# A change to a kernel

A Trainium2 kernel in raw Bass. Each change is traced through the code before it is run; then its result is given, and at the end why.

## The inputs

From the reference program:

~~~python
kernel_name = 'mk_recurrent_d1_jaxref_r4_da2846'
_drawn_inputs = setup_inputs
def setup_inputs(seed: int=0):
    np.random.seed(seed)
    _w = jnp.asarray
    def _L0_attn_setup():
        import jax, jax.numpy as jnp
        import numpy as np
        D_IN = 512
        D_OUT = 512
        NUM_HEADS = 16
        HEAD_DIM = D_OUT // NUM_HEADS
        BLOCK_SIZE = 512
        BATCH = 4
        key = jax.random.key(seed)
        k_x, k_q, k_k, k_v, k_o = jax.random.split(key, 5)
        scale = 1.0 / np.sqrt(D_IN)
        return {'x': jax.random.normal(k_x, (BATCH, BLOCK_SIZE, D_IN), dtype=jnp.float32), 'Wq': jax.random.normal(k_q, (D_OUT, D_IN), dtype=jnp.float32) * scale, 'Wk': jax.random.normal(k_k, (D_OUT, D_IN), dtype=jnp.float32) * scale, 'Wv': jax.random.normal(k_v, (D_OUT, D_IN), dtype=jnp.float32) * scale, 'Wo': jax.random.normal(k_o, (D_OUT, D_OUT), dtype=jnp.float32) * scale}
    _L0_attn_in = _L0_attn_setup()
    def _L0_ffn_setup():
        import jax, jax.numpy as jnp
        import numpy as np
        B, S, D, H = (4, 512, 512, 2048)
        def fwht(x):
            orig_shape = x.shape
            n = orig_shape[-1]
            x = x.reshape(-1, n)
            h = 1
            while h < n:
                xb = x.reshape(-1, n // (2 * h), 2, h)
                a = xb[:, :, 0, :]
                b = xb[:, :, 1, :]
                x = jnp.stack([a + b, a - b], axis=2).reshape(-1, n)
                h *= 2
            scale = jnp.asarray(1.0 / np.sqrt(n), dtype=x.dtype)
            return (x * scale).reshape(orig_shape)
        key = jax.random.key(seed)
        kx, k1, k2, k3 = jax.random.split(key, 4)
        x = jax.random.normal(kx, (B, S, D), dtype=jnp.float32)
        W1 = jax.random.normal(k1, (H, D), dtype=jnp.float32) * (1.0 / np.sqrt(D))
        W2 = jax.random.normal(k2, (D, H), dtype=jnp.float32) * (1.0 / np.sqrt(H))
        W3 = jax.random.normal(k3, (H, D), dtype=jnp.float32) * (1.0 / np.sqrt(D))
        return {'x': x, 'W1': W1, 'W2': W2, 'W3': W3}
    _L0_ffn_in = _L0_ffn_setup()
    _d = {'L0_attn_x': _L0_attn_in['x'], 'L0_attn_Wq': _L0_attn_in['Wq'], 'L0_attn_Wk': _L0_attn_in['Wk'], 'L0_attn_Wv': _L0_attn_in['Wv'], 'L0_attn_Wo': _L0_attn_in['Wo'], 'L0_ffn_W1': _L0_ffn_in['W1'], 'L0_ffn_W2': _L0_ffn_in['W2'], 'L0_ffn_W3': _L0_ffn_in['W3']}
    _x0 = _d['L0_attn_x']
    _d['L0_attn_x'] = jax.random.normal(jax.random.fold_in(jax.random.key(seed), 1), (2, 1024, 512), dtype=_x0.dtype)
    del _x0
    return _d
def setup_inputs(seed=0):
    import zlib
    import numpy as np
    out = dict(_drawn_inputs(seed))
    spreads = {}
    factors = {}
    for name, (base, spread) in spreads.items():
        noise = np.random.default_rng([zlib.crc32(name.encode()), seed]).standard_normal(out[name].shape)
        drawn = base * np.exp(spread * noise) if base else spread * noise
        out[name] = jnp.asarray(drawn.astype(out[name].dtype))
    for name, factor in factors.items():
        out[name] = (out[name] * factor).astype(out[name].dtype)
    return out
~~~

## The kernel

This version passes the check below. Parts that the changes do not touch are left out, as marked.

~~~python
import concourse.bass as bass
from concourse import mybir
from contextlib import ExitStack
import itertools
F32 = mybir.dt.float32
F32R = mybir.dt.float32r
F16 = mybir.dt.float16
BF16 = mybir.dt.bfloat16
ALU = mybir.AluOpType
ACT = mybir.ActivationFunctionType
AX = mybir.AxisListType
P = 128
B, S, D = 2, 1024, 512
HID = 2048
NH, DH = 16, 32
KT = D // P
# ... lines 17 to 59 left out
SCALE_AT, HIGH_AT = [1, 2], [2, 3]
# ... lines 61 to 67 left out
GROUPS = 4
# ... lines 69 to 74 left out
X16_ORDER = [t for g in sorted(X16_AFTER) for t in X16_AFTER[g]]
SCAN_AFTER = {10: (1,), 13: (2, 3)}
SQUARES_AFTER = {8: (0,), 13: (1,)}
SQUARES_OF_V = {4: (2,), 5: (3,)}
SCAN_FIRST, SCAN_GROUP = 4, 2
SPLIT_WK_AFTER, ROOT_AFTER = 1, 2
BUSY_FIRST, BUSY_LAST = 42, 6
STATS_AT = [(0, 1), (1, 1)]
NORM_AT = [(1, 0), (2, 0)]
FFN_ALL = NH * GROUPS * GMM
def ffn_upto(g):
    even, last = SLOTS - NS, SLOTS + 2
    if g < even:
        return FFN_PRE + (g + 1) // NS * GROUPS * GMM + sum(FFN_SHARE[:(g + 1) % NS])
    done = FFN_PRE + even * GROUPS * GMM // NS
    return min(FFN_ALL, done + (FFN_ALL - done) * (g + 1 - even) // (last + 1 - even))
def ffn_slot(i):
    return next(g for g in range(-1, SLOTS + DRAIN) if ffn_upto(g) > i)
# ... lines 93 to 98 stand in the diff
    with ctx:
        def sb(name, shape, dt, stack=ctx):
            return stack.enter_context(nc.sbuf_tensor(name, shape, dt))
        def bank(name, banks=1):
            return ctx.enter_context(nc.psum_tensor(name, [P, banks, W], F32))
        def sem(name):
            return ctx.enter_context(nc.semaphore(name))
        ident = sb("ident", [P, P], F32)
        had_r = sb("had_r", [P, P], F32R)
        v_scale = sb("v_scale", [P, D], F32)
        v_unscale = sb("v_unscale", [P, KT], F32)
        causal = sb("causal", [P, S], BF16)
        ident_b = sb("ident_b", [P, P], BF16)
        with ExitStack() as r:
            wv_raw = sb("wv_raw", [P, KT, D], F32, r)
            wht_mid = sb("wht_mid", [P, JT, P], F32, r)
        ctx_nat = sb("ctx_nat", [P, NT, D], F32)
        w13 = sb("w13", [P, 2, D], F32)
# ... lines 117 to 132 left out
        wv_hi = sb("wv_hi", [P, KT, D], F16)
        wv_lo = sb("wv_lo", [P, KT, D], F16)
# ... lines 135 to 139 left out
        with ExitStack() as r:
            qk_st16 = [sb(f"qk16_st{i}", [P, 2, 2 * S], F16, r) for i in (1, 2)]
        wo_hi = sb("wo_hi", [P, KT, D], F32R)
        wo_lo = sb("wo_lo", [P, KT, D], F32R)
        with ExitStack() as r:
# ... lines 145 to 148 left out
            p_hi = [sb(f"p_hi{s}", [P, widths[s]], F16, r) for s in range(NS)]
            p_lo = [sb(f"p_lo{s}", [P, widths[s]], F16, r) for s in range(NS)]
            squares = sb("squares", [P, 2 * D], F16, r)
            sb("room_after_p", [P, 4 * KT * S - 2 * sum(widths) - 2 * D], F16, r)
            w13_hi0 = sb("w13_hi0", [P, 2, D], F16, r)
            w13_lo0 = sb("w13_lo0", [P, 2, D], F16, r)
            mx = [sb(f"mx{i}", [P, NT], F32, r) for i in range(2)]
            with ExitStack() as q:
                m16_hi = sb("m16_hi", [NT, 2 * P], F16, q)[:, 0:P]
                m16_lo = sb("m16_lo", [NT, 2 * P], F16, q)[:, 0:P]
# ... lines 159 to 161 left out
            with ExitStack() as q:
                qk16_lo3 = sb("qk16_lo3", [P, 2 * W], F16, q)
# ... lines 164 to 167 left out
            x16_hi = sb("x16_hi", [P, KT, S], F16, r)
            x16_lo = sb("x16_lo", [P, KT, S], F16, r)
            vparts = sb("vparts", [P, NT, NH, VC], F16, r)
            with ExitStack() as q:
                qk16_hi = [sb(f"qk16_hi{i}", [P, 2 * W], F16, q)[:, 0:W] for i in range(NB)]
                qk16_lo = [t[:, 0:W] for t in (*(sb(f"qk16_lo{i}", [P, 2 * W], F16, q) for i in range(NB - 1)), qk16_lo3)]
# ... lines 174 to 177 left out
            w13_hi = [w13_hi0, sb("w13_hi1", [P, 2, D], F16, r)]
            w13_lo = [w13_lo0, sb("w13_lo1", [P, 2, D], F16, r)]
# ... lines 180 to 184 left out
            with ExitStack() as q:
                qk_st16.insert(0, sb("qk16_st0", [P, 2, 2 * S], F16, q))
# ... lines 187 to 189 left out
        g_hi = [sb("g_hi0", [P, JT // 2, D], F16)]
        sb("room_after_g_hi0", [P, JT // 2, D], F16)
        g_lo = [sb("g_lo0", [P, JT // 2, D], F16)]
        sb("room_after_g_lo0", [P, JT // 2, D], F16)
        ct_hi = [sb(f"ct_hi{i}", [P, KT, P], F32R) for i in range(2)]
        ct_lo = [sb(f"ct_lo{i}", [P, KT, P], F32R) for i in range(2)]
        g_hi.append(sb("g_hi1", [P, JT // 2, D], F16))
        sb("room_after_g_hi1", [P, JT // 2, D], F16)
        g_lo.append(sb("g_lo1", [P, JT // 2, D], F16))
        sb("room_after_g_lo1", [P, JT // 2 * D - 2 * P], F16)
        h_hi = [sb(f"h_hi{i}", [P, JT // 2, P], F16) for i in range(2)]
        w2_hi = [sb(f"w2_hi{i}", [P, D], F32R)[:] for i in range(2)]
        w2_lo = [sb(f"w2_lo{i}", [P, D], F32R)[:] for i in range(2)]
        h_lo = [sb(f"h_lo{i}", [P, JT // 2, P], F16) for i in range(2)]
# ... lines 204 to 216 left out
        split_hi, split_lo = sem("split_hi"), sem("split_lo")
# ... lines 218 to 220 left out
            sem(n) for n in ("xn_done", "xt_ps", "xt_hi_done", "xt_lo_done"))
        proj_ps, proj_hi_done, proj_lo_done = (sem(n) for n in ("proj_ps", "proj_hi_done", "proj_lo_done"))
        wv_in, wv_abs, bound_ps, v_scale_step, unscale_ps, unscale_done = (
            sem(n) for n in ("wv_in", "wv_abs", "bound_ps", "v_scale_step", "unscale_ps", "unscale_done"))
        wv_scaled, wv_hi_done, wv_lo_done = sem("wv_scaled"), sem("wv_hi_done"), sem("wv_lo_done")
        wo_in, wo_hi_done, wo_lo_done = sem("wo_in"), sem("wo_hi_done"), sem("wo_lo_done")
        qk_stored = [sem(f"qk_stored{i}") for i in range(NB)]
        wht_loaded = [sem(f"wht_loaded{i}") for i in range(2)]
        wht_step, wht_stored = sem("wht_step"), sem("wht_stored")
        ones_ready, ssq_ready = sem("ones_ready"), sem("ssq_ready")
        stack_in = [sem(f"stack_in{i}") for i in range(3)]
        max_ps, max_done, mt_ps, m_hi_done, m_lo_done, m_in = (
            sem(n) for n in ("max_ps", "max_done", "mt_ps", "m_hi_done", "m_lo_done", "m_in"))
        scores_ps, exp_done, mask_done, p_hi_done, p_lo_done, pv_done = (
            sem(n) for n in ("scores_ps", "exp_done", "mask_done", "p_hi_done", "p_lo_done", "pv_done"))
        max_begun, mask_begun = sem("max_begun"), sem("mask_begun")
        o_copied, rden_done, sum_done, ctx_done = (
            sem(n) for n in ("o_copied", "rden_done", "sum_done", "ctx_done"))
# ... lines 239 to 244 stand in the diff
            sem(n) for n in ("ct_ps", "ct_hi_done", "ct_lo_done", "attn_ps", "attn_done"))
        w2_sum, w2_sum_ps, g_scale_step = sem("w2_sum"), sem("w2_sum_ps"), sem("g_scale_step")
        wqk_sum, wqk_sum_ps, qk_scale_step = sem("wqk_sum"), sem("wqk_sum_ps"), sem("qk_scale_step")
        had_ready, w2_hi_done, w2_lo_done = sem("had_ready"), sem("w2_hi_done"), sem("w2_lo_done")
        had_ps, g_hi_done, g_lo_done, g_stored = (
            sem(n) for n in ("had_ps", "g_hi_done", "g_lo_done", "g_stored"))
        g_in = [sem(f"g_in{i}") for i in range(2)]
        h_hi_done = [sem(f"h_hi_done{i}") for i in range(2)]
        h_lo_done = [sem(f"h_lo_done{i}") for i in range(2)]
        h_used = [sem(f"h_used{i}") for i in range(2)]
        silu_t, silu_s = sem("silu_t"), sem("silu_s")
        silu_a = [sem(f"silu_a{i}") for i in range(2)]
        x_again = [sem(f"x_again{i}") for i in range(2)]
        y_done = [sem(f"y_done{i}") for i in range(2)]
        y_stored = [sem(f"y_stored{i}") for i in range(2)]
        block = ctx.enter_context(nc.Block())
        NQ = 2 * KT
        def split_no(b, i):
            return b * NQ + i
        raw = [*stage, w13[:, 0, :], w13[:, 1, :]]
        def weights_loaded(b, i):
            return (b * len(range(i % 5, NQ, 5)) + i // 5 + 1) * 16
# ... lines 267 to 269 left out
        def after(e, s, count):
            if count > 0:
                e.wait_ge(s, count)
# ... lines 273 to 296 left out
        def scan_tile(t):
            if t < SCAN_FIRST:
                return (w13[:], stages[:, 0:2, :], wv_raw[:, 0:2, :], wv_raw[:, 2:4, :])[t]
# ... lines 300 to 302 left out
        def scale_steps(t):
            return 5 * next(n + 1 for n, tiles in enumerate(scan_groups) if t in tiles)
# ... lines 305 to 327 left out
        def load_stack(sp, n):
            for part, of in enumerate((slice(0, 3, 2), slice(0, 4, 3), slice(1, 3))):
                rows, heads = slice(part * DH, (part + 1) * DH), slice(n % NH * DH, (n % NH + 1) * DH)
# ... lines 331 to 345 left out
        for j in range(1, NH):
            for r, at in enumerate(max_slots(j)):
# ... lines 348 to 354 left out
        WO_PLAN = {SLOTS - NS + at: kt for kt, at in enumerate(WO_AT)}
        GROUP_PLAN = {}
        for j in range(NH):
            for c in range(NC):
                for m in range(2):
                    GROUP_PLAN.setdefault(ffn_slot((j * GROUPS + 2 * c + m + 1) * GMM - 1), []).append((j, c, m))
        @block.sync
        def _(sp):
            begin_at_one(sp, *y_stored)
            def load_weight(b, i):
                if i >= 5:
                    sp.wait_ge(split_lo, split_no(b, i) - 4)
# ... lines 367 to 393 left out
            def project(b):
                for i in range(5 if b == 0 else NQ - 1, NQ):
                    load_weight(b, i)
                if b > 0:
                    sp.wait_ge(silu_s, b * NT)
                sp.dma_start(wv_raw[:], wv.rearrange("(k p) d -> p k d", p=P)).then_inc(wv_in, 16)
                if b == 0:
                    load_slab(1)
                for g, (c, m, o) in enumerate(QK_GROUPS):
                    sp.wait_ge(proj_lo_done, b * NG + g + 1)
                    for part in range(2):
                        if b == 0:
                            sp.dma_start(qk_parts[2 * m + part, o * P:(o + 1) * P, c * W:(c + 1) * W].bitcast(F32),
                                         (qk_hi, qk_lo)[part][g % NB][:].bitcast(F32)).then_inc(qk_stored[g % NB], 16)
                        else:
                            sp.dma_start(qk_parts16[2 * m + part, o * P:(o + 1) * P, c * W:(c + 1) * W],
                                         (qk16_hi, qk16_lo)[part][g % NB][:]).then_inc(qk_stored[g % NB], 16)
                    if b == 0 and g in SLABS:
                        step, slab = SLABS[g]
                        step(slab)
                    if b == 0:
# ... lines 415 to 421 stand in the diff
                        if b > 0:
                            for i in range(2):
                                sp.wait_ge(y_stored[i], 1 + b * (NT // 2) * 16)
                        load_stack(sp, b * NH)
# ... lines 426 to 432 stand in the diff
                    sp.wait_ge(w13_sum, t)
                elif t == 1:
                    sp.wait_ge(split_lo, NQ)
                elif t == 2:
                    sp.wait_ge(wv_lo_done, KT)
# ... lines 438 to 447 stand in the diff
                    for row, part in ((STACK, m_hi), (STACK + 1, m_lo)):
                        sp.dma_start(q_st[0][n % 3][row:row + 1, :].rearrange("o (t p) -> o t p", p=P).bitcast(F32),
                                     part[:].bitcast(F32)).then_inc(m_in, 16)
                else:
                    for row, part in ((STACK, m16_hi), (STACK + 1, m16_lo)):
                        sp.dma_start(q_st[1][n % NH % 3][row:row + 1, :].rearrange("o (t p) -> o t p", p=P), part[:]
                                     ).then_inc(m_in, 16)
            def heads(b):
                n0 = b * NH
                for j in range(NH):
                    n = n0 + j
                    if j + 2 < NH:
                        after(sp, scores_ps, n * NS)
# ... lines 461 to 467 stand in the diff
                        store_slab(2)
# ... lines 469 to 475 stand in the diff
                                 ).then_inc(wo_in, 16)
                sp.wait_ge(p_lo_done, (n0 + NH) * NS)
                if b == 0:
                    sp.wait_ge(wht_stored, D // P * 16)
                    for a in range(3):
                        load_w2b(a)
                    sp.wait_ge(wo_lo_done, (b + 1) * KT)
                    for a in range(3, 5):
                        load_w2b(a)
            def load_w2b(a):
                sp.dma_start(raw[a % 5], w2b_dram[a]).then_inc(w2_in[a % 5], 16)
            def tail(b):
                if b == 0:
                    for a in range(0, JT, 2):
                        for i in range(a + 5, min(a + 7, JT)):
                            sp.wait_ge(w2_lo_done, i - 4)
                            load_w2b(i)
                        sp.wait_ge(g_lo_done, a + 2)
                        half, at = divmod(a, JT // 2)
                        for part, src in ((0, g_hi), (1, g_lo)):
                            sp.dma_start(g_dram[part, :, a:a + 2, :], src[half][:, at:at + 2, :]
                                         ).then_inc(g_stored, 16)
                else:
                    sp.wait_ge(g_stored, JT * 16)
                    sp.wait_ge(pv_done, B * NH * NS)
                    for half in range(2):
                        for part, dst in ((0, g_hi), (1, g_lo)):
                            sp.dma_start(dst[half][:], g_dram[part, :, half * (JT // 2):(half + 1) * (JT // 2), :]
# ... lines 504 to 519 left out
                if b + 1 < B:
                    for i in range(5, NQ - 1):
# ... lines 522 to 536 left out
        def _(pool):
# ... lines 538 to 548 left out
            def slab_step(s, st, half, part):
                if s == D // P - 1:
                    src, dst = (wht_in[1], wht_in[0]) if st % 2 == 0 else (wht_in[0], wht_in[1])
                elif s == 2 and st >= 2:
                    src, dst = (wht_in[0], wht_in[1]) if st % 2 == 0 else (wht_in[1], wht_in[0])
                else:
                    src, dst = (wht_in[s % 2], wht_mid) if st % 2 == 0 else (wht_mid, wht_in[s % 2])
                h = 1 << st
                sv = src[:].rearrange("p (g two h) d -> p g two (h d)", two=2, h=h)
                dv = dst[:].rearrange("p (g two h) d -> p g two (h d)", two=2, h=h)
# ... lines 559 to 571 left out
                if n > 1:
                    at = (slice(None), slice(part * n // 2, (part + 1) * n // 2))
                    o, a, c = dv[at][:, :, half, :], sv[at][:, :, 0, :], sv[at][:, :, 1, :]
                else:
                    at = slice(part * h * P // 2, (part + 1) * h * P // 2)
                    o, a, c = dv[:, :, half, at], sv[:, :, 0, at], sv[:, :, 1, at]
                pool.tensor_tensor(o, a, c, ALU.subtract if half else ALU.add).then_inc(wht_step, 1)
            def transform_slab(s, stages=4):
                for st in range(stages):
                    for half in range(2):
                        for part in range(2):
                            slab_step(s, st, half, part)
# ... lines 584 to 589 left out
            def w13_low(n, piece):
                pool.wait_ge(w13_hi_done, 2 * n + piece // 2 + 1)
                at = (slice(None), piece // 2, slice(piece % 2 * (D // 2), (piece % 2 + 1) * (D // 2)))
                pool.wait_ge(w13_scaled, 2 * n + piece // 2 + 1)
                pool.tensor_tensor(w13_lo[n % 2][at], w13[at], w13_hi[n % 2][at], ALU.subtract
                                   ).then_inc(w13_lo_done, 1)
            def combine(n, c):
                pool.wait_ge(o_copied, n * NC + c + 1)
                pool.tensor_tensor(o_sb[c][:, :, 0:DH], o_sb[c][:, :, 0:DH], o_sb[c][:, :, DH:2 * DH], ALU.add
                                   ).then_inc(sum_done, 1)
                pool.wait_ge(rden_done, n * NC + c + 1)
                pool.wait_ge(sum_done, n * NC + c + 1)
                j = n % NH
                pool.tensor_tensor(ctx_nat[:, c * TPC:(c + 1) * TPC, j * DH:(j + 1) * DH], o_sb[c][:, :, 0:DH],
                                   rden[c][:].unsqueeze(2).broadcast_to([P, TPC, DH]), ALU.mult
                                   ).then_inc(ctx_done, 1)
            late = iter([(st, half, part) for st in range(2, 4) for half in range(2) for part in range(2)])
            def late_steps(count):
                for st, half, part in itertools.islice(late, count):
                    slab_step(2, st, half, part)
            def heads(b):
                for j in range(NH):
                    n = b * NH + j
                    for s in range(TPC):
# ... lines 614 to 620 stand in the diff
                    if n < 2:
                        late_steps(1)
                    mask(n * NS + 2 * TPC)
                    combine(n, 0)
                    for s in range(2 * TPC + 1, NS):
                        mask(n * NS + s)
                        if n < LAST_SLAB_AT - 1 and s >= NS - 2:
                            late_steps(1)
                        of = j - LAST_SLAB_AT
                        if b == 0 and 0 <= of < 8 and s >= NS - 2:
                            slab_step(D // P - 1, of // 2, of % 2, s - NS + 2)
                combine(b * NH + NH - 1, 1)
            for b in range(B):
                if b > 0:
                    pool.wait_ge(h_used[1], 1 + b * NT)
                pool.memset(vparts[:, :, :, 2 * DH:VN], 1.0).then_inc(ones_ready, 1)
                if b == 0:
                    pool.memset(ones_r[:].bitcast(F32), 1.0).then_inc(ones_ready, 1)
                    pool.memset(w13_ssq[:], 0.0).then_inc(ssq_ready, 1)
                    pool.memset(w2_ssq[:], 0.0).then_inc(ssq_ready, 1)
                    pool.memset(qk_ssq[:], 0.0).then_inc(ssq_ready, 1)
# ... lines 642 to 650 stand in the diff
        @block.scalar
        def _(act):
            def split_weight(b, i):
                act.wait_ge(weight_in[i % 5], weights_loaded(b, i))
                act.activation(w_hi[i // KT][:, i % KT, :], raw[i % 5], ACT.Copy).then_inc(split_hi, 1)
            def split_wv(b, kt):
                act.wait_ge(wv_scaled, b * KT + kt + 1)
                act.activation(wv_hi[:, kt, :], wv_raw[:, kt, :], ACT.Copy, scale=WV_TOP).then_inc(wv_hi_done, 1)
            def root(b, half):
                c = slice(half * TPC, (half + 1) * TPC)
                act.wait_ge(var_done, 2 * b + half + 1)
                act.activation(std[:, c], var[:, c], ACT.Sqrt).then_inc(sqrt_done, 1)
            def xt(b, t):
                act.wait_ge(xt_ps, b * NT + t + 1)
                if b > 0 and t == 0:
                    act.wait_ge(h_used[0], 1 + b * NT)
                act.activation(xt_hi[:, :, t * P:(t + 1) * P], xt_bank(t).rearrange("p (k c) -> p k c", k=KT),
                               ACT.Copy).then_inc(xt_hi_done, 1)
# ... lines 669 to 672 left out
            def project(b):
# ... lines 674 to 691 left out
                for g in range(NQK):
# ... lines 693 to 697 left out
                        root(b, 1)
                    for t in XT_AFTER.get(g, ()):
                        xt(b, t)
                    if g - 1 in WV_AT:
                        for kt in WV_AT[g - 1]:
                            split_wv(b, kt)
                    for t in X16_AFTER.get(g, ()):
                        x16(b, t)
                    if b == 0:
                        for t in SQUARES_AFTER.get(g, ()):
                            w13_squares(t)
                        for slab, piece in W2_SQUARES.get(g, ()):
                            w2_squares(slab, piece)
                if b == 0:
                    act.wait_ge(had_in, 16)
                    act.activation(had_r[:], had[:], ACT.Copy).then_inc(had_ready, 1)
                for t in range(NT):
                    g = NQK + t
# ... lines 716 to 726 stand in the diff
                        for slab, piece in W2_SQUARES_OF_V.get(t, ()):
                            w2_squares(slab, piece)
                        if t in QK_SQUARES_OF_V:
                            for piece in range(2):
                                wqk_squares(QK_SQUARES_OF_V[t], piece)
                    if t == MT_BEFORE - 1:
                        maxima_hi(b * NH)
            def wqk_squares(m, piece):
                act.wait_ge(ssq_ready, 3)
                after(act, wqk_sum, 2 * m + piece)
                act.activation(squares[:], w_hi[m][:, 2 * piece:2 * piece + 2, :].rearrange("p k d -> p (k d)").bitcast(F32),
# ... lines 738 to 745 stand in the diff
                c, k = STEPS[q % NS]
                need, end = score_cols(c, k)
                start = score_start(q // NS, need, end)
                act.wait_ge(scores_ps, q + 1)
                after(act, p_lo_done, q - NE + 1)
                act.activation(expd[q % NE][:, 0:end - need], SB[q % 2][:, 0, need - start:end - start],
                               ACT.Exp, scale=1.0 if q < NH * NS else qk_back[:, 0:1]).then_inc(exp_done, 1)
            def probs_hi(q):
                n, s = divmod(q, NS)
                need, end = score_cols(*STEPS[s])
                act.wait_ge(exp_done, q + 1)
                if diagonal(s) is not None:
                    act.wait_ge(mask_done, masks_before(n, s) + 1)
                after(act, pv_done, q - NS + 1)
                act.activation(p_hi[s][:], expd[q % NE][:, 0:end - need], ACT.Copy
                               ).then_inc(p_hi_done, 1)
            def copy_o(n, c):
                act.wait_ge(pv_done, n * NS + (NS if c else TPC))
                after(act, ctx_done, (n - 1) * NC + c + 1)
                act.activation(o_sb[c][:], O[:, 0, 0:TPC * VN].rearrange("p (t v) -> p t v", v=VN), ACT.Copy
                               ).then_inc(o_copied, 1)
            def tanh(n, c):
                act.wait_ge(ffn_ps, n * GROUPS + 2 * c + 1)
# ... lines 769 to 772 left out
                after(act, w13_scale_step, scale_steps(n) if n < NH else 0)
                act.activation(hidden_part(n, c), F[0][:], ACT.Tanh, scale=w13_half[:, n % NH:n % NH + 1]).then_inc(tanh_done, 1)
            def w13_squares(n):
                if n == 0:
                    act.wait_ge(w13_in, 16)
# ... lines 778 to 780 left out
                act.activation(scan_tile(n) if n else w13_hi[0][:], scan_tile(n), ACT.Square,
                               accum_out=w13_ssq[:, n:n + 1]).then_inc(w13_sum, 1)
            def w2_squares(slab, piece):
                column = w2_squares_done(slab - 1) + piece
                act.wait_ge(ssq_ready, 2)
                if slab == 0 and piece == 0:
                    act.wait_ge(x16_lo_done, x16_no(0, 5))
                if column:
                    act.wait_ge(w2_sum, column)
                if slab < 3:
                    act.wait_ge(wht_step, (slab + 1) * 16)
                else:
                    act.wait_ge(wht_loaded[1], 32)
                v = wht_in[slab % 2][:].rearrange("p a d -> p (a d)")
                if slab < 2:
                    act.activation(SB[1][:, 0, :], v[:, piece * W:(piece + 1) * W], ACT.Square,
                                   accum_out=w2_ssq[:, column:column + 1]).then_inc(w2_sum, 1)
                else:
                    act.activation(squares[:], v[:, piece * 2 * D:(piece + 1) * 2 * D], ACT.Square,
                                   scale=1.0 if slab == 2 else 4.0,
# ... lines 801 to 806 stand in the diff
                act.wait_ge(mt_ps, n + 1)
                if n - 1 in SUM_PLAN:
                    act.wait_ge(w13_sum_ps, SUM_PLAN[n - 1] + 1)
                if n - 1 == W2_SUM_AT:
                    act.wait_ge(w2_sum_ps, 1)
                if n - 1 == W2_SUM_AT:
                    act.wait_ge(wqk_sum_ps, 1)
                after(act, m_in, n * 32)
                if n < NH:
                    act.activation(m_hi[:], X[0:NT, 0, 0:P], ACT.Copy, scale=-1.0).then_inc(m_hi_done, 1)
                else:
                    act.activation(m16_hi[:], X[0:NT, 0, 0:P], ACT.Copy, scale=-1.0 / M_TOP).then_inc(m_hi_done, 1)
            def heads(b):
                n0 = b * NH
                act.preload_act_table(ACT.Exp)
                act.wait_ge(split_lo, split_no(b, NQ))
                for i in range(NB):
                    act.wait_ge(qk_stored[i], (b + 1) * (NQK // NB) * QK_STORES)
                for g in range(SLOTS + DRAIN):
                    j, s = divmod(g, NS)
                    if s == COPY_AT[0] and j < NH:
                        copy_o(n0 + j, 0)
                    if s == COPY_AT[1] and j > 0:
                        copy_o(n0 + j - 1, 1)
                    if g < SLOTS:
                        exp(n0 * NS + g)
                    if 1 <= g <= SLOTS:
                        probs_hi(n0 * NS + g - 1)
                    for jf, c, m in GROUP_PLAN.get(g - 1, []):
                        if m == 0:
                            tanh(n0 + jf, c)
                    if b == 0 and s == SQUARES_AT and j + SCAN_FIRST < NH:
                        w13_squares(j + SCAN_FIRST)
# ... lines 840 to 848 stand in the diff
                    if 0 <= g - SLOTS - CT_AT - 1 < 2:
                        ct_high(b, g - SLOTS - CT_AT - 1)
            def ct_high(b, t):
                act.wait_ge(ct_ps, b * NT + t + 1)
                if t >= 2:
                    act.wait_ge(attn_ps, b * NT + t - 1)
                act.activation(ct_hi[t % 2][:], ct_bank(t).rearrange("p (k c) -> p k c", k=KT),
                               ACT.Copy).then_inc(ct_hi_done, 1)
            def tail(b):
                def hidden_hi(t, halves=(0, 1)):
                    for i in halves:
                        act.wait_ge(h_used[i], 1 + t + b * NT)
                        act.activation(h_hi[i][:], hidden[:, i * (JT // 2):(i + 1) * (JT // 2), bass.ds(t * P, P)],
                                       ACT.Copy).then_inc(h_hi_done[i], 1)
                def w2_high(a):
                    act.wait_ge(w2_in[a % 5], (a // 5 + 1) * 16)
                    if a >= 2:
                        act.wait_ge(had_ps, a - 1)
# ... lines 867 to 918 left out
        def _(dve):
            begin_at_one(dve, *silu_a)
            def split_weight(b, i):
                dve.wait_ge(split_hi, split_no(b, i) + 1)
                hi, lo = w_hi[i // KT], w_lo[i // KT]
                dve.tensor_tensor(lo[:, i % KT, :], raw[i % 5], hi[:, i % KT, :].bitcast(F32),
                                  ALU.subtract).then_inc(split_lo, 1)
# ... lines 926 to 952 left out
            def statistics(b, half):
                for t in range(half * TPC, (half + 1) * TPC):
                    for i, (first, _) in enumerate(X_PARTS):
# ... lines 956 to 988 left out
            def scale_of_w13(n):
# ... lines 990 to 992 left out
                dve.tensor_scalar(power, w13_sum_bank(n).bitcast(mybir.dt.int32), 1, 0x7F800000,
                                  ALU.logical_shift_right, ALU.bitwise_and).then_inc(w13_scale_step, 1)
                dve.wait_ge(w13_scale_step, 5 * n + 1)
                dve.tensor_scalar(scale, power, 0x7F800000, 0, ALU.bitwise_xor, ALU.bitwise_or
                                  ).then_inc(w13_scale_step, 1)
                dve.tensor_scalar(w13_half[at], w13_pow[at], 2.0 ** 49 / X_TOP, None, ALU.mult
                                  ).then_inc(w13_scale_step, 1)
                dve.scalar_tensor_tensor(w13_unscale[at], w13_pow[at], 2.0 ** 100 / X_TOP ** 2, w13_pow[at], ALU.mult,
                                         ALU.mult).then_inc(w13_scale_step, 1)
                dve.wait_ge(w13_scale_step, 5 * n + 2)
                dve.tensor_scalar(w13_scale[at], w13_scale[at], 2.0 ** -51, 2.0 ** 76, ALU.mult, ALU.min
                                  ).then_inc(w13_scale_step, 1)
            def scale_of_g():
# ... lines 1006 to 1008 left out
                dve.wait_ge(w13_scale_step, scale_steps(JT - 1))
# ... lines 1010 to 1139 left out
            def split_wo(b, kt):
# ... lines 1141 to 1143 left out
                dve.tensor_scalar(wo_hi[:, kt, :], w13[:, kt % 2, :], v_unscale[:, kt:kt + 1], None, ALU.mult
                                  ).then_inc(wo_hi_done, 1)
                dve.wait_ge(wo_hi_done, b * KT + kt + 1)
                dve.scalar_tensor_tensor(wo_lo[:, kt, :], w13[:, kt % 2, :], v_unscale[:, kt:kt + 1],
                                         wo_hi[:, kt, :].bitcast(F32), ALU.mult, ALU.subtract
                                         ).then_inc(wo_lo_done, 1)
# ... lines 1150 to 1156 left out
            def hide(n, c):
                dve.wait_ge(gate_done, n * NC + c + 1)
                dve.wait_ge(ffn_ps, n * GROUPS + 2 * c + 2)
                dve.scalar_tensor_tensor(hidden_part(n, c), hidden_part(n, c), H_BACK, F[1][:], ALU.mult, ALU.mult
                                         ).then_inc(hidden_done, 1)
            def heads(b):
                n0 = b * NH
                for g in range(SLOTS + DRAIN):
                    j, s = divmod(g, NS)
                    for jm, r in MAX_PLAN.get(g - 1, []):
                        maxima(n0 + jm, r)
                    if 1 <= g <= SLOTS:
                        probs_lo(n0 * NS + g - 1)
                    if s == COPY_AT[0] and j < NH:
                        denominators(n0 + j, 0)
                    if s == COPY_AT[1] and j > 0:
                        denominators(n0 + j - 1, 1)
                    for jf, c, m in GROUP_PLAN.get(g - 1, []):
                        if m == 0:
                            gate(n0 + jf, c)
                        else:
                            hide(n0 + jf, c)
                    if g - 1 in WO_PLAN:
                        split_wo(b, WO_PLAN[g - 1])
                    if g - 1 in MT_PLAN:
                        maxima_lo(n0 + MT_PLAN[g - 1])
# ... lines 1183 to 1262 left out
        def _(pe):
# ... lines 1264 to 1279 left out
            def project(b):
                def first_groups():
                    def products(g, p):
                        r = QK_GROUPS[g][2]
                        w, v = (w_hi, w_hi, w_lo)[p][0], (xt_hi, xt_lo, xt_hi)[p]
                        for kt in range(KT):
                            if g == 0 and p == 0:
                                pe.wait_ge(split_hi, split_no(b, kt) + 1)
                            if g == 0 and p == 2:
                                pe.wait_ge(split_lo, split_no(b, kt) + 1)
# ... lines 1290 to 1302 left out
                def group(g):
# ... lines 1304 to 1308 left out
                    if g < NQK:
                        c, m, r = QK_GROUPS[g]
                        pe.wait_ge(xt_lo_done, b * NT + (c + 1) * TPC)
                        pe.wait_ge(split_lo, split_no(b, (m + 1) * KT))
# ... lines 1313 to 1380 left out
            def maxima(n, r):
# ... lines 1382 to 1384 left out
                if r == 1:
                    after(pe, m_lo_done, n)
                else:
                    after(pe, max_done, n * NT + r - 1)
                if r == 1 and n == 0:
                    pe.wait_ge(w13_scale_step, 1)
                if r == 1 and n - 2 in SUM_PLAN:
                    pe.wait_ge(w13_scale_step, 5 * SUM_PLAN[n - 2] + 1)
# ... lines 1393 to 1406 left out
            def scores(q):
# ... lines 1408 to 1413 left out
                after(pe, exp_done, q - 1)
                pe.matmul(SB[q % 2][:, 0, 0:end - start], k_st[n // NH][n % NH % 3][0:STACK + 2, k * P:(k + 1) * P],
                          q_st[n // NH][n % NH % 3][0:STACK + 2, start:end], start=True, stop=True).then_inc(scores_ps, 1)
            def context(q):
# ... lines 1418 to 1420 left out
                if s == 0 and n % NH == 0:
                    pe.wait_ge(proj_lo_done, (n // NH + 1) * NG)
                if k == 0:
                    after(pe, o_copied, n * NC + c)
                pe.wait_ge(p_lo_done, q + 1)
                v = vparts[:, k, n % NH, 0:VN]
                for t in range(need // P, end // P):
                    at = t * P - need
                    first = (t - c * TPC) * VN
                    pe.matmul(O[:, 0, first:first + VN], p_hi[s][:, at:at + P], v, start=k == 0 and t == c * TPC, stop=False,
                              skip_group_check=True)
                    mm = pe.matmul(O[:, 0, first + DH:first + VN], p_lo[s][:, at:at + P], v[:, DH:VN], start=False,
                                   stop=t == k,
                                   skip_group_check=True)
                mm.then_inc(pv_done, 1)
            def ffn(n, first, end):
                for i in range(first, end):
                    g, k = divmod(i, GMM)
# ... lines 1439 to 1445 stand in the diff
                        after(pe, hidden_done if m else gate_done, n * NC + c)
                    w = (w13_hi, w13_hi, w13_lo)[p][n % 2][:, m, kt * P:(kt + 1) * P]
                    v = (x16_hi, x16_lo, x16_hi)[p][:, kt, c * W:(c + 1) * W]
                    mm = pe.matmul(F[m][:, 0, :], w, v, start=k == 0, stop=k == GMM - 1)
                    if k == GMM - 1:
                        mm.then_inc(ffn_ps, 1)
            def heads(b):
                n0 = b * NH
                pe.wait_ge(ones_ready, 4 * (b + 1) + 1)
                pe.wait_ge(proj_lo_done, (b + 1) * NG - 2)
                def some_ffn(at, upto):
                    while at < upto:
                        j, i = divmod(at, GROUPS * GMM)
                        end = min(GROUPS * GMM, i + upto - at)
                        ffn(n0 + j, i, end)
                        at += end - i
                for g in range(SLOTS + DRAIN):
                    if g < SLOTS - 2 and g % 2 == 0:
                        scores(n0 * NS + g)
                        scores(n0 * NS + g + 1)
                    elif SLOTS - 2 <= g < SLOTS:
                        scores(n0 * NS + g)
# ... lines 1468 to 1470 left out
                    for jm, r in MAX_PLAN.get(g, []):
                        maxima(n0 + jm, r)
                    for first, end in CTX_PLAN.get(g, []):
                        for q in range(first, end):
                            context(n0 * NS + q)
                    if g in MT_PLAN:
                        transpose_maxima(n0 + MT_PLAN[g])
# ... lines 1478 to 1482 left out
                    if g == SLOTS + CT_AT:
                        pe.wait_ge(ctx_done, (n0 + NH - 1) * NC + 1)
                        pe.wait_ge(max_done, (n0 + NH) * NT)
                        pe.wait_ge(m_lo_done, n0 + NH)
# ... lines 1487 to 1499 left out
            def tail(b):
# ... lines 1501 to 1511 left out
                def attention_out(t):
                    if t == 0:
                        pe.wait_ge(wo_lo_done, (b + 1) * KT)
# ... lines 1515 to 1565 left out
def kernel(L0_attn_x, L0_attn_Wq, L0_attn_Wk, L0_attn_Wv, L0_attn_Wo, L0_ffn_W1, L0_ffn_W2, L0_ffn_W3):
# ... lines 1567 to 1575 left out
    arrays = {
# ... lines 1577 to 1581 left out
        "w1w3": np.ascontiguousarray(np.stack([tiles(L0_ffn_W1), tiles(L0_ffn_W3)], axis=2)),
# ... lines 1583 to 1586 left out
    args = [nc.dram_tensor(n, a.shape, mybir.dt.from_np(a.dtype), kind="ExternalInput").ap()
            for n, a in arrays.items()]
    out = nc.dram_tensor("out", (B, S, D), F32, kind="ExternalOutput").ap()
# ... lines 1590 to 1592 left out
~~~

## The check

Each version is built for the chip and then run in the instruction-level simulator with its race detector on. The run must end, and the outputs must be finite and agree with the reference within bounds. A version can fail by a data race, a semaphore race, a deadlock, NaN or inf, wrong values, a read of memory that it has not written, or a refusal by the build. The simulator fills memory that was never written with NaN and refuses most reads of bytes that still belong to an earlier tile.

## Change 1, to the kernel above

~~~diff
--- before.py
+++ after.py
@@ -93,6 +93,7 @@
 def build(nc, x, wq, wk, wv, wo, w1w3, w2, hadamard, out):
     qk_parts = nc.dram_tensor("qk_parts", [4, D, S], F32R, kind="Internal").ap()
     qk_parts16 = nc.dram_tensor("qk_parts16", [4, D, S], F16, kind="Internal").ap()
+    w13_parts = nc.dram_tensor("w13_parts", [NH, 2, P, 2, D], F16, kind="Internal").ap()
     w2b_dram = nc.dram_tensor("w2_butterflied", [JT, P, D], F32, kind="Internal").ap()
     g_dram = nc.dram_tensor("w2_transformed", [2, P, JT, D], F16, kind="Internal").ap()
     ctx = ExitStack()
@@ -239,6 +240,7 @@
         x16_hi_done, x16_lo_done = sem("x16_hi_done"), sem("x16_lo_done")
         w13_scaled, w13_sum, w13_sum_ps, w13_scale_step, scan_in = sem("w13_scaled"), sem("w13_sum"), sem("w13_sum_ps"), sem("w13_scale_step"), [sem(f"scan_in{i}") for i in range(3)]
         w13_in, w13_hi_done, w13_lo_done = sem("w13_in"), sem("w13_hi_done"), sem("w13_lo_done")
+        w13_stored, w13_back = sem("w13_stored"), [sem(f"w13_back{i}") for i in range(2)]
         ffn_ps, tanh_done, gate_done, hidden_done = (
             sem(n) for n in ("ffn_ps", "tanh_done", "gate_done", "hidden_done"))
         ct_ps, ct_hi_done, ct_lo_done, attn_ps, attn_done = (
@@ -415,7 +417,7 @@
                         for t in SCAN_AFTER.get(g, ()):
                             scan_w13(t)
                     if g == KT:
-                        load_w13(b * NH)
+                        (load_w13, reload_w13)[b](b * NH)
                     if g == FIRST_STACK:
                         for i in range(NB):
                             sp.wait_ge(qk_stored[i], (b * (NQK // NB) + (FIRST_HEAD_GROUP - i) // NB + 1) * QK_STORES)
@@ -426,7 +428,9 @@
                         load_stack(sp, b * NH + 1)
                 for i in range(NB):
                     sp.wait_ge(qk_stored[i], (b + 1) * (NQK // NB) * QK_STORES)
-                load_w13(b * NH + 1)
+                (load_w13, reload_w13)[b](b * NH + 1)
+                if b == 0:
+                    store_w13(0)
                 store_maxima(b * NH)
             def scan_w13(t):
                 if t > SCAN_FIRST:
@@ -438,10 +442,18 @@
                 sp.dma_start(scan_tile(t), w1w3[t]).then_inc(scan_in[t % 3], 16)
             def load_w13(n):
                 after(sp, w13_lo_done, 4 * n)
-                after(sp, wo_lo_done, n // NH * KT)
-                if n % NH == 0:
-                    sp.wait_ge(split_lo, split_no(n // NH, 5))
-                sp.dma_start(w13[:], w1w3[n % NH]).then_inc(w13_in, 16)
+                if n == 0:
+                    sp.wait_ge(split_lo, split_no(0, 5))
+                sp.dma_start(w13[:], w1w3[n]).then_inc(w13_in, 16)
+            def store_w13(n):
+                for part, src in enumerate((w13_hi, w13_lo)):
+                    sp.dma_start(w13_parts[n, part], src[n % 2][:]).then_inc(w13_stored, 16)
+            def reload_w13(n):
+                if n == NH:
+                    sp.wait_ge(w13_stored, NH * 32)
+                after(sp, ffn_ps, (n - 1) * GROUPS)
+                for part, dst in enumerate((w13_hi, w13_lo)):
+                    sp.dma_start(dst[n % 2][:], w13_parts[n % NH, part]).then_inc(w13_back[n % 2], 16)
             def store_maxima(n):
                 sp.wait_ge(m_lo_done, n + 1)
                 if n < NH:
@@ -461,7 +473,11 @@
                         load_stack(sp, n + 2)
                         if b == 0 and j + SCAN_FIRST < NH:
                             scan_w13(j + SCAN_FIRST)
-                        load_w13(n + 2)
+                        if b == 0:
+                            load_w13(n + 2)
+                            store_w13(n + 1)
+                        else:
+                            reload_w13(n + 2)
                     if j + 1 < NH:
                         store_maxima(n + 1)
                     if b == 0 and j == LAST_SLAB_AT - 1:
@@ -469,7 +485,10 @@
                         load_slab(3)
                     if b == 0 and j == LAST_SLAB_AT + 8:
                         store_slab(D // P - 1)
-                sp.wait_ge(w13_lo_done, 4 * (n0 + NH))
+                if b == 0:
+                    sp.wait_ge(w13_lo_done, 4 * NH)
+                else:
+                    sp.wait_ge(split_lo, split_no(b, NQ))
                 for half in range(2):
                     after(sp, wo_lo_done, b * KT + 2 * half if half else 0)
                     sp.dma_start(w13[:], wo[half * 2 * P:(half + 1) * 2 * P, :].rearrange("(k p) d -> p k d", p=P)
@@ -614,7 +633,7 @@
                         mask(n * NS + s)
                     if j > 0:
                         combine(n - 1, 1)
-                    if j + 1 < NH:
+                    if b == 0 and j + 1 < NH:
                         for piece in range(4):
                             pool.wait_ge(exp_done, n * NS + 4 + piece)
                             w13_low(n + 1, piece)
@@ -642,9 +661,9 @@
                     pool.wait_ge(xn_done, NT)
                     transform_slab(0)
                     transform_slab(1)
-                for piece in range(4):
-                    w13_low(b * NH, piece)
                 if b == 0:
+                    for piece in range(4):
+                        w13_low(0, piece)
                     transform_slab(2, 2)
                 heads(b)
             end_phase(pool, 1)
@@ -716,11 +735,11 @@
                     act.wait_ge(proj_ps, b * NG + g + 1)
                     act.activation(vparts[:, t, :, DH:2 * DH], group_bank(g).rearrange("p (h d) -> p h d", h=NH),
                                    ACT.Copy, scale=V_BACK).then_inc(proj_hi_done, 1)
-                    if t == 1:
+                    if b == 0 and t == 1:
                         for m in range(2):
-                            scale_w13(b * NH, m)
+                            scale_w13(0, m)
                         for m in range(2):
-                            w13_high(b * NH, m)
+                            w13_high(0, m)
                     if b == 0:
                         for tile in SQUARES_OF_V.get(t, ()):
                             w13_squares(tile)
@@ -738,8 +757,7 @@
                                ACT.Square, accum_out=qk_ssq[:, 2 * m + piece:2 * m + piece + 1]).then_inc(wqk_sum, 1)
             def scale_w13(n, m):
                 act.wait_ge(w13_in, (n + 1) * 16)
-                if n < NH:
-                    act.wait_ge(w13_scale_step, scale_steps(n))
+                act.wait_ge(w13_scale_step, scale_steps(n))
                 act.activation(w13[:, m, :], w13[:, m, :], ACT.Copy, scale=w13_scale[:, n % NH:n % NH + 1]
                                ).then_inc(w13_scaled, 1)
             def exp(q):
@@ -801,6 +819,7 @@
                                    accum_out=w2_ssq[:, column:column + 1]).then_inc(w2_sum, 1)
             def w13_high(n, m):
                 after(act, ffn_ps, (n - 1) * GROUPS)
+                after(act, w13_stored, (n - 1) * 32)
                 act.wait_ge(w13_scaled, 2 * n + m + 1)
                 act.activation(w13_hi[n % 2][:, m, :], w13[:, m, :], ACT.Copy).then_inc(w13_hi_done, 1)
             def maxima_hi(n):
@@ -840,9 +859,9 @@
                     if b == 0 and (j, s) in W2_SQUARES_OF_HEAD:
                         w2_squares(*W2_SQUARES_OF_HEAD[j, s])
                     for m in range(2):
-                        if s == SCALE_AT[m] and j + 1 < NH:
+                        if b == 0 and s == SCALE_AT[m] and j + 1 < NH:
                             scale_w13(n0 + j + 1, m)
-                        if s == HIGH_AT[m] and j + 1 < NH:
+                        if b == 0 and s == HIGH_AT[m] and j + 1 < NH:
                             w13_high(n0 + j + 1, m)
                     if g - 1 in MT_PLAN:
                         maxima_hi(n0 + MT_PLAN[g - 1])
@@ -1439,7 +1458,10 @@
                     c, m = divmod(g, 2)
                     kt, p = divmod(k, 3)
                     if i == 0:
-                        pe.wait_ge(w13_lo_done, 4 * (n + 1))
+                        if n < NH:
+                            pe.wait_ge(w13_lo_done, 4 * (n + 1))
+                        else:
+                            pe.wait_ge(w13_back[n % 2], (n - NH) // 2 * 32 + 32)
                     if g == 1 and k == 0 and n % NH == 0:
                         pe.wait_ge(proj_lo_done, (n // NH + 1) * NG)
                     if k == 0:
~~~

### Trace

1. Hunks in order.
- `build`: new DRAM tensor `w13_parts` [16, 2, 128, 2, 512] F16.
- Semaphores: `w13_stored` and two `w13_back`.
- `project` (SP): the load of tile b*NH becomes `(load_w13, reload_w13)[b]`, tile b*NH+1 likewise, and `store_w13(0)` follows for b = 0.
- `load_w13`: drops its `wo_lo_done` wait and serves batch 0 only. `store_w13` and `reload_w13` are new.
- `heads` (SP): b = 0 loads n+2 and stores n+1; b = 1 reloads n+2. The wait before the `wo` load splits by batch.
- Pool: `w13_low` runs for b = 0 only, in two places.
- ACT: `scale_w13` and `w13_high` run for b = 0 only; `w13_high` gains a wait on `w13_stored`.
- PE: `ffn` waits on `w13_back` for n >= 16.

2. Shapes and operands. `w13_hi[i]` and `w13_lo[i]` are [P, 2, D] F16, 2048 bytes a partition, and `w13_parts[n, part]` is [P, 2, D] F16. No cast occurs, so SP may issue these copies; the Trainium skill's DMA page reserves casting for GpSimd. The outer dimension is 128, giving k = 16 engines and few descriptors. No SBUF is added.

3. Is a tile complete when it is stored? `store_w13(n)` has no wait of its own. `store_w13(0)` follows `load_w13(1)`, whose `after(sp, w13_lo_done, 4 * n)` waits for 4. Pool makes four increments per tile, each after `w13_hi_done` of its half. So value 4 means both hi halves and all four lo pieces of tile 0 exist. In `heads`, n = 0: `load_w13(2)` waits for 8, then tile 1 is stored. At n = 13, `load_w13(15)` waits for 60 and tile 14 is stored. The source bytes are ready in each case.

4. May a tile be overwritten while its store reads it? `w13_high(2)` writes `w13_hi[0]`, whose earlier content is tile 0; it waits `w13_stored >= 32`. Pool's `w13_low(2)` follows `w13_hi_done`, so it inherits that wait. Yet does 32 mean store 0? Store 0 contributes hi 16 and lo 16. Store 1 is issued after `load_w13(2)` with no wait on store 0 in the printed lines between, and `scale_w13(2)` needs that load, not store 1. So store 1 may be in flight at the wait for 32. The Trainium skill's DMA page says completion is not FIFO per issuing engine and warns of two DMAs in flight sharing a semaphore. Store 1's increments could in principle replace some of store 0's. This is a possible semaphore race; store 0 is, however, issued a whole load and store_maxima earlier.

5. Does the new ACT wait close a cycle in batch 0? `w13_high(15)` needs 14 * 32 = 448, the stores of tiles 0 to 13. Tile 13 is stored at n = 12 after `load_w13(14)`, which needs `w13_lo_done >= 56`, tiles 0 to 13. None of that needs `w13_high(15)`. No cycle appears here.

6. Which tiles are stored altogether? The name `store_w13` is new, so every call is in the diff. `project` with b = 0 calls tile 0. The call `store_w13(n + 1)` stands beside `load_w13(n + 2)`, inside `if j + 2 < NH:`, under `if b == 0:`. NH is 16, so j runs 0 to 13 and the stored tiles are 1 to 14. At j = 14 and j = 15 the block is skipped. After the loop, b = 0 does `sp.wait_ge(w13_lo_done, 4 * NH)` and goes to the `wo` loads. Is tile 15 stored there? No call stands there, nor anywhere else in the diff.

7. What does the missing store do? Fifteen tiles give 15 * 2 * 16 = 480 on `w13_stored`. In batch 1 SP reaches `if g == KT:` and calls `reload_w13(16)`, which begins `if n == NH: sp.wait_ge(w13_stored, NH * 32)`, that is 512. `begin_at_one(sp, *y_stored)` names a different semaphore. No other instruction increments `w13_stored`. The value stops at 480, so SP waits for ever. The rest of batch 1's SP stream, the stack loads among them, never issues. PE's `w13_back[0] >= 32` for n = 16 is never met either.

8. The reload counts otherwise: n = 16 and 17 wait for 32 on their own slot, n = 18 for 64, and n = 31 for (15 // 2) * 32 + 32 = 256, the total of eight reloads. Reload 18 waits for `ffn_ps` 17 * 4 = 68, which means tile 16's products are done. Reload 16 waits for 60, tile 14's last reader of slot 0. These agree.

9. `w13` after the removals. In batch 1 it serves as `raw[3]` and `raw[4]`, and then as `wo`. The new `split_lo >= split_no(1, 8)` = 16 follows both ACT's and DVE's reads of all eight pieces. The removed `wo_lo_done` wait of `load_w13` protected only loads for n >= 16, which no longer exist.

10. Batch 1 vs ACT waits. `w13_scaled`, `w13_hi_done` and `w13_lo_done` now end at batch 0's totals; the printed batch 1 Pool, ACT and PE lines no longer wait past them.

11. Ranking. The overlap in step 4 is a possible failure that depends on unusual completion order or on how strictly the detector counts shared increments. The shortfall in step 7 is arithmetic and occurs on every schedule: 480 can never meet 512. The forecast is a run that stalls in batch 1's projection.

Verdict before the run: it deadlocks (chance of passing: 2 in 100).

### Result

The version deadlocked.

~~~text
DeadlockException: Deadlock detected!
simulate(): machine quiescent with 10 timeline(s) still parked — deadlock:
  Core 0: SP is stuck at I-464 (EventSemaphore, just before kernel.py:456): w13_stored (Sem188) is 480 and must be >= 512. Everything found on this core that adds to it has run; SP I-338 (DMACopy, kernel.py:450) is the last in program order.
  Core 0: ACT is stuck at I-4451 (Activation, kernel.py:702): qk_stored1 (Sem146) is 160 and must be >= 192. SP I-468 (DMACopy, kernel.py:411) would add 16, but comes 3 instructions after I-464, where SP is stuck; 5 more instructions would add to it.
  Core 0: PL is stuck at I-1685 (EventSemaphore, just before kernel.py:607): exp_done (Sem165) is 192 and must be >= 193. ACT I-4507 (Activation, kernel.py:769) would add 1, but comes 32 instructions after I-4451, where ACT is stuck; 191 more instructions would add to it.
  Core 0: DVE is stuck at I-7723 (TensorScalarPtr, kernel.py:1074): proj_hi_done (Sem131) is 33 and must be >= 34. ACT I-4451 (Activation, kernel.py:702) would add 1, but ACT is stuck at it; 14 more instructions would add to it.
  Core 0: PE is stuck at I-13396 (EventSemaphore, just before kernel.py:
~~~

## Trying a fix

Step 7 found this: SP is stuck at I-464 because `w13_stored` is 480 and must be >= 512; ACT, PL and DVE trail it, and the PE line is cut. Tile 15 needs its store, with step 4's shared count ordered and the late stores finished before `ct_high`.

~~~diff
--- before.py
+++ after.py
@@ -447,4 +447,5 @@
                 sp.dma_start(w13[:], w1w3[n]).then_inc(w13_in, 16)
             def store_w13(n):
+                after(sp, w13_stored, n * 32)
                 for part, src in enumerate((w13_hi, w13_lo)):
                     sp.dma_start(w13_parts[n, part], src[n % 2][:]).then_inc(w13_stored, 16)
@@ -488,4 +489,5 @@
                 if b == 0:
                     sp.wait_ge(w13_lo_done, 4 * NH)
+                    store_w13(NH - 1)
                 else:
                     sp.wait_ge(split_lo, split_no(b, NQ))
@@ -869,4 +871,6 @@
                         ct_high(b, g - SLOTS - CT_AT - 1)
             def ct_high(b, t):
+                if t == 0:
+                    act.wait_ge(w13_stored, NH * 32)
                 act.wait_ge(ct_ps, b * NT + t + 1)
                 if t >= 2:
~~~

Sixteen stores give 512, so `reload_w13(16)` proceeds. Each store's increments now follow all earlier ones. `ct_hi` likely lies over slot 0 of the tiles, so the ACT wait keeps its first write behind tile 14's store; SP reaches the last store without needing `ct_high`. Batch 1 remains untested: a dropped wait may have ordered a left-out read, or a reload may meet another tile's bytes. A pass is more likely than not. Chance of passing: 72 in 100.

The patched version passed the check.

The run confirms the missing store: with tile 15 stored, the reload's wait is met and batch 1 passes; no chip ran it. `store_w13(NH - 1)` cures that fault. The other two waits add order beyond it: SP gives up having two tiles' stores in flight, and ACT waits for all sixteen before its first `ct_high`. The latter rests on a guess at left-out lines, marked likely. Neither wait was run alone.

## Why change 1 failed

A wait for a total is met only if the calls that feed it make up that total. `store_w13(n + 1)` shares the guard of `load_w13(n + 2)`, `if j + 2 < NH:`, which suits a load two heads ahead but loses the last store. Before the change no such total existed: each batch loaded and split its own tiles. A chip would hang too: the Trainium skill's page on debugging hangs names unsatisfiable semaphore waits as a cause.

The trace in hindsight. The forecast was right, and steps 6 and 7 decided it.

On the shared-semaphore doubt of step 4, the printed part of the deadlock message names no race. An increment that a wait does not count is safe if it is ordered after the wait or after the increments that the wait counted. By the printed lines of change 1, store 1's increments are ordered neither after the wait for 32 nor after store 0's increments. The patched version supplies the second order with `after(sp, w13_stored, n * 32)`.

To carry over. When tiles are stored inside a loop guarded for a look-ahead, such as `if j + 2 < NH:`, count the calls over the whole loop and outside it, and compare the sum of increments with the constant in the wait that needs them all.
